# A change to a kernel

A Trainium2 kernel in raw Bass. Each change is traced through the code before it is run; then its result is given, and at the end why.

## The inputs

From the reference program:

~~~python
kernel_name = 'mk_xattn_ffn_d2_seqx_r4_6aefb0'
~~~

The reference program's inputs, by name, type and shape:

~~~text
x: float32 [8, 112, 256]
ctx_1024: float32 [8, 375, 256]
mask_SxS2_fk0: float32 [112, 375]
L0_xattn_w_q: float32 [256, 256]
L0_xattn_b_q: float32 [256]
L0_xattn_w_kv: float32 [256, 512]
L0_xattn_b_kv: float32 [512]
L0_xattn_w_out: float32 [256, 256]
L0_xattn_b_out: float32 [256]
L0_ffn_centroids: float32 [8, 256]
L0_ffn_Wp: float32 [256, 256]
L0_ffn_bp: float32 [256]
L0_ffn_W1: float32 [8, 256, 1024]
L0_ffn_b1: float32 [8, 1024]
L0_ffn_W2: float32 [8, 1024, 256]
L0_ffn_b2: float32 [8, 256]
L1_xattn_Wq: float32 [256, 256]
L1_xattn_Wkv: float32 [512, 256]
L1_xattn_Wout: float32 [256, 256]
L1_ffn_w1: float32 [1024, 256]
L1_ffn_conv_w: float32 [1024, 1, 3]
L1_ffn_conv_b: float32 [1024]
L1_ffn_w2: float32 [256, 1024]
~~~

## The kernel

This version passes the check below. Parts that the changes do not touch are left out, as marked.

~~~python
import concourse.bass as bass
from concourse import mybir
from contextlib import ExitStack
F32 = mybir.dt.float32
F32R = mybir.dt.float32r
BF16 = mybir.dt.bfloat16
I32 = mybir.dt.int32
U32 = mybir.dt.uint32
ALU = mybir.AluOpType
ACT = mybir.ActivationFunctionType
AX = mybir.AxisListType
B, S, D = 8, 112, 256
# ... lines 13 to 32 left out
def xattn_ffn_kernel(nc, x, ctx, mask, w_q0, b_q0, w_kv0, b_kv0, w_out0, b_out0, centroids, w_p, b_p,
# ... lines 34 to 39 left out
        return scope[-1].enter_context(nc.psum_tensor(name, list(shape), dt))
    phase_sems = []
    past_sems = []
    def sem(name):
        phase_sems.append(nc.alloc_semaphore(name))
        return phase_sems[-1]
    def begin_phase():
        if past_sems:
            nc.clear_and_free_semaphores(list(past_sems))
        past_sems.clear()
        past_sems.extend(phase_sems)
        phase_sems.clear()
    def end_phase():
        scope.pop()
    xn_rows = nc.dram_tensor("xn_rows", (T, D), F32)
    y_slots = nc.dram_tensor("y_slots", (NT * 128, D), F32)
    ct_dram = nc.dram_tensor("ct_dram", (B, 128, 2 * DC * SKP), F32)
    with main:
        x_sb = sb("x_sb", [S, B, D])
        ident = sb("ident", [128, 128])
        ones = sb("ones", [128, 128])
        xn = sb("xn", [S, B, D])
        w_ud = sb("w_ud", [128, 2 * D * FC])
        wu = w_ud[:, 0:FC * D].rearrange("p (c k) -> p c k", c=FC)
        wd = w_ud[:, FC * D:2 * FC * D].rearrange("p (c k) -> p c k", c=DC)
        wmean = sb("wmean", [128, 2])
        slot = sb("slot", [S, 2, B], U32)
        share = sb("share", [S, 2, B])
        wp_x = sb("wp_x", [128, DC, D + E])
        bp_x = sb("bp_x", [S, D + E])
        cen = sb("cen", [E, D])
        b1_nat = sb("b1_nat", [E * FC, 128])
        w_raw = sb("w_raw", [128, 4, DC, D])
        mask_sb = sb("mask_sb", [S, SK])
        w2_all = sb("w2_all", [128, E, FC * D])
        b1_t = sb("b1_t", [128, E, FC])
        cen_s = sb("cen_s", [E, 4])
        cen_c = sb("cen_c", [E, D])
        cen_t = sb("cen_t", [128, DC, E])
        cen_t2 = sb("cen_t2", [128, DC, E])
        cn = sb("rt_cn", [S, E])
        ncn1 = sb("rt_ncn1", [S, E])
        y_junk = sb("rt_y_junk", [S, D])
        nsq = sb("rt_nsq", [S, B])
        floor = sb("rt_floor", [S, B])
        root = sb("rt_root", [S, B])
        at = 0
        yx = w_ud[0:S, at:at + B * (D + E)].rearrange("p (b n) -> p b n", b=B)
        at += B * (D + E)
        y_xnt = w_ud[:, at:at + 4 * DC * S].rearrange("p (i c s) -> p i c s", i=4, c=DC)
        at += 4 * DC * S
        wp_t = w_ud[:, at:at + DC * D].rearrange("p (c d) -> p c d", c=DC)
        at += DC * D
        bp_t = w_ud[:, at:at + DC * S].rearrange("p (c s) -> p c s", c=DC)
        xn_kept = nc.alloc_semaphore("xn_kept")
        setup = ExitStack()
        scope.append(setup)
        with setup:
# ... lines 98 to 104 stand in the diff
                    nc.gpsimd.memset(ones[:], 1.0).then_inc(id_zero, 1)
                    pool.wait_ge(id_zero, 1)
                    nc.gpsimd.affine_select(out=ident[:], in_=ident[:], compare_op=ALU.not_equal, fill=1.0,
                                            base=0, pattern=[[-1, 128]], channel_multiplier=1).then_inc(id_done, 1)
        end_phase()
        def chain(name):
            s = sem(name)
            n = [0]
            def bind(eng):
                def link(ins):
                    n[0] += 1
                    ins.then_inc(s, 1)
                    eng.wait_ge(s, n[0])
                return link
            return bind
        def load_w2(sp, e, done):
            sp.dma_start(w2_all[:, e].rearrange("p (c d) -> p c d", c=FC),
                         w_2[e].rearrange("(c p) d -> p c d", p=128)).then_inc(done, 16)
        def attention_layer(tag, scale, sources, transposed, x_from, bias_q, bias_kv, bias_out, mask):
            st = ExitStack()
            scope.append(st)
            with st:
                wr = sb(f"{tag}_wr", [128, 2, 4, DC, D], F32R)
                qz = sb(f"{tag}_qz", [128, 2, 2, DC, T], F32R)
                kp = sb(f"{tag}_kp", [128, 2, 2, DC, SKP], F32R)
                first = x_from is not None
                w2_flat = w2_all[:].rearrange("p e n -> p (e n)")
                lent_to = [2 * FC * D]
                def lent(rows, n):
                    lent_to[0] += n
                    return w2_flat[0:rows, lent_to[0] - n:lent_to[0]]
                if first:
                    ctx_sb = lent(KP, 3 * KC * D).rearrange("p (i c d) -> p i c d", i=3, c=KC)
                    ct_raw = sb(f"{tag}_ct_raw", [128, DC, SK])
                ct_bufs = 1 if first else 2
                ct_all = sb(f"{tag}_ct", [128, ct_bufs, 2, DC, SKP], F32R)
                vx = lent(KP, 2 * KC * H * 32).rearrange("p (i c h d) -> p i c h d", i=2, c=KC, h=H)
                es = lent(S, 2 * 4 * SKP).rearrange("p (i r n) -> p i r n", i=2, r=4)
                et = lent(KP, 2 * KC * 4 * S).rearrange("p (i c n) -> p i c n", i=2, c=KC)
                mx = sb(f"{tag}_mx", [S, 2, 4])
                shift = sb(f"{tag}_shift", [S, 2, 4])
                avs = lent(128, 2 * 4 * S).rearrange("p (i n) -> p i n", i=2)
                if first:
                    k_raw = sb(f"{tag}_k_raw", [128, DC, SKP])
                    ot_raw = sb(f"{tag}_ot_raw", [128, DC * S])
                else:
                    k_raw = lent(128, DC * SKP).rearrange("p (c n) -> p c n", c=DC)
                    ot_raw = lent(128, DC * S)
                rsum = sb(f"{tag}_rsum", [S, H])
                o_sb = sb(f"{tag}_o", [S, H, DH])
                ot = sb(f"{tag}_ot", [128, 2, DC * S], F32R)
                stats = sb(f"{tag}_stats", [S, B, 6])
                mv = sb(f"{tag}_mv", [S, B, 2])
                var = sb(f"{tag}_var", [S, B])
                power = sb(f"{tag}_power", [S, B])
                rstd = sb(f"{tag}_rstd", [S, B])
                tick = sb(f"{tag}_tick", [1, 4])
                side = sb(f"{tag}_side", [128, 2])
                if first:
                    xnt = sb(f"{tag}_xnt", [128, 2, DC, HALF], F32R)
                    qp = sb(f"{tag}_qp", [128, 2, DC, HALF], F32R)
                else:
                    xnt, qp = xh
                    back = w2_flat[0:S, 0:2 * B * D].rearrange("p (j b d) -> p j b d", j=2, b=B)
                if mask is None:
# ... lines 170 to 232 left out
                y_xt_out = sem(f"{tag}_y_xt_out")
                y_ps = sem(f"{tag}_y_ps")
                y_out = sem(f"{tag}_y_out")
                y_sq = sem(f"{tag}_y_sq")
                y_floor = sem(f"{tag}_y_floor")
                y_root = sem(f"{tag}_y_root")
                h_max = sem(f"{tag}_h_max")
                h_floor = sem(f"{tag}_h_floor")
                h_recip = sem(f"{tag}_h_recip")
                h_scale = sem(f"{tag}_h_scale")
                h_round = sem(f"{tag}_h_round")
                h_quant = sem(f"{tag}_h_quant")
                h_hi = sem(f"{tag}_h_hi")
                conv_in = sem(f"{tag}_conv_in")
                fw_out = sem(f"{tag}_fw_out")
                NQ = 4 * B
                keys0, values0 = [("k", 0, 0), ("k", 0, 1)], [("v", 0, 0), ("v", 0, 1)]
                queries0 = [("xt", 0, 0), ("xt", 0, 1), ("q", 0, 0), ("q", 0, 1)]
                if first:
                    order = [("ct", 0, 0), ("ct", 0, 1), ("bias",)] + queries0[:2] + keys0 + queries0[2:] + values0
                    order += [("bv",), ("bo",)]
                else:
                    order = [("wt", 1), ("wt", 0), ("wt", 2), ("wt", 3)] + [("fw", q) for q in range(3)] + keys0 + values0
                    order += [("fw", q) for q in range(3, 8)] + queries0
                    order += [("k", 1, 0), ("k", 1, 1), ("v", 1, 0), ("v", 1, 1)]
                late = 0 if first else 4
                ahead = 1 if first else 2
                parts = (0, 4, B) if first else (0, 3, 4, B)
                for t in range(-1, NQ + 4):
                    b, g = divmod(t, 4)
                    step = [("et", t, kc) for kc in range(KC)] + [("av", t - 1)]
                    step = [u for u in step if 0 <= u[1] < NQ]
                    work = [[("v", b + 1, 0)], [("avt", b - 1), ("k", b + 1, 0)], [("ot", b - 1), ("v", b + 1, 1), ("k", b + 1, 1)],
                            [("ct", b + 2, 0), ("ct", b + 2, 1), ("y", b - 1)]][g]
                    order += step + [u for u in work if 0 <= u[1] < B and (u[0] not in "kv" or u[1] >= ahead)]
                    order += {2: [("xt", 1, 0), ("xt", 1, 1)], 3: [("q", 1, 0)], 4: [("q", 1, 1)]}.get(t - late, [])
                    if first:
                        order += {14: [("wp",)], 15: [("cen",)], 18: [("fold",)]}.get(t, [])
                    else:
                        order += {24: [("h", 0)], 25: [("h", 1)]}.get(t, [])
                order = [u for u in order if first or u[0] != "ct"]
                place = {u: i for i, u in enumerate(order)}
                def bank(*unit):
                    return ring[place[unit] % 4]
                def wait_free(pe, *unit):
                    if place[unit] >= 4:
                        pe.wait_ge(ring_read[place[unit] % 4], place[unit] // 4)
                def wait_filled(eng, *unit):
                    eng.wait_ge(ring_filled[place[unit] % 4], place[unit] // 4 + 1)
                def wait_read(eng, *unit):
                    eng.wait_ge(ring_read[place[unit] % 4], place[unit] // 4 + 1)
                def is_filled(*unit):
                    return ring_filled[place[unit] % 4]
                def is_read(*unit):
                    return ring_read[place[unit] % 4]
                def columns(b):
                    return slice(b * S, (b + 1) * S)
                def head_sorted(t, e):
                    return t.rearrange("p (n e r d) -> p n e r d", e=2, r=4, d=DH)[:, :, e]
# ... lines 292 to 298 stand in the diff
                            sp.dma_start(ctx_sb[:, b % 3], ctx[b].rearrange("(c p) d -> p c d", p=KP))\
                                .then_inc(ctx_in[b % 3], 16)
                        def keep_context(b):
                            if b:
                                sp.wait_ge(ct_lo, 2 * b)
                            else:
                                wait_read(sp, "ct", 0, 0)
                                wait_read(sp, "ct", 0, 1)
                                sp.wait_ge(filled, 3)
                            sp.dma_start(ct_dram[b], ct_all[:, 0].rearrange("p i c n -> p (i c n)").bitcast(F32)).then_inc(ct_kept, 16)
                        def load_x(half):
                            bs = slice(4 * half, 4 * half + 4)
                            sp.dma_start(x_sb[:, bs], x_from.rearrange("b s d -> s b d")[:, bs]).then_inc(x_in[half], 16)
                        if first:
                            load_x(0)
                            load_ctx(0)
                            sp.dma_start(w_raw[:, 1], sources[1]).then_inc(w_in[1], 16)
                            sp.dma_start(b_row[:, 0:D], bias_q.rearrange("(o n) -> o n", o=1)).then_inc(b_in, 16)
                            sp.dma_start(b_row[:, D:3 * D], bias_kv.rearrange("(o n) -> o n", o=1)).then_inc(b_in, 16)
                            sp.dma_start(w_raw[:, 0], sources[0]).then_inc(w_in[0], 16)
                            for which in (2, 3):
                                sp.dma_start(w_raw[:, which], sources[which]).then_inc(w_in[which], 16)
                            load_x(1)
                            sp.dma_start(bo[:], bias_out.rearrange("(o n) -> o n", o=1)
                                         .broadcast_to([S, D])).then_inc(bo_in, 16)
                        if first:
                            load_ctx(1)
                            load_ctx(2)
                            sp.dma_start(wp_x[:, :, 0:D], w_p.rearrange("(c p) n -> p c n", p=128)).then_inc(small_in, 16)
                            sp.dma_start(bp_x[:, 0:D], b_p.rearrange("(o n) -> o n", o=1).broadcast_to([S, D]))\
                                .then_inc(small_in, 16)
                            sp.dma_start(cen[:], centroids).then_inc(small_in, 16)
                            sp.dma_start(b1_nat[:], b_1.rearrange("e (c p) -> (e c) p", p=128)).then_inc(small_in, 16)
                            for b in range(B):
                                if b == 2:
                                    for e in range(2):
                                        load_w2(sp, e, w2_first)
                                keep_context(b)
                                if b + 3 < B:
                                    load_ctx(b + 3)
                            for lo, hi in ((0, 4), (4, 7), (7, B)):
                                sp.wait_ge(y_normal, hi)
                                sp.dma_start(xn_rows.rearrange("(b s) d -> s b d", s=S)[:, lo:hi], xn[:, lo:hi]).then_inc(xn_kept, 16)
                            sp.wait_ge(w2_first, 32)
                            sp.wait_ge(ct_kept, 16 * B)
                            sp.wait_ge(small_in, 64)
                        else:
                            sp.dma_start(cw[:], conv_w.rearrange("(c p) o k -> p c (o k)", p=128)).then_inc(conv_in, 16)
                            sp.dma_start(cb[:], conv_b.rearrange("(c p) -> p c", p=128),
                                         allow_slow_non_contiguous=True).then_inc(conv_in, 16)
                            sp.wait_ge(conv_in, 32)
                    @block.gpsimd
                    def _(pool):
                        g_ = nc.gpsimd
                        def context(b, c):
                            wait_read(pool, "ct", b, c)
                            wait_filled(pool, "k", b - 1, 1)
                            wait_filled(pool, "v", b - 1, 1)
                            pool.wait_ge(ct_kept, 16 * b)
# ... lines 358 to 395 left out
                        def next_quantized(b):
# ... lines 397 to 399 left out
                            g_.tensor_scalar(xr[:, b], xr[:, b], NR, dq[:, 0, b:b + 1], ALU.subtract, ALU.mult).then_inc(h_quant, 1)
                        def norms(part, lo, hi):
# ... lines 402 to 404 left out
                            g_.tensor_tensor(root[:, lo:hi], floor[:, lo:hi], power[:, lo:hi], ALU.pow).then_inc(y_root, 1)
# ... lines 406 to 411 left out
                        def gather(b):
                            for j in range(2):
                                g_.indirect_dma_start(
                                    out=back[:, j, b], out_offset=None, in_=y_slots[:],
                                    in_offset=bass.IndirectOffsetOnAxis(ap=slot[:, j, b:b + 1], axis=0))\
                                    .then_inc(back_in[b], 16)
                        if not first:
                            load_turned(0)
                            for b in range(4):
                                gather(b)
                            load_turned(1)
                        g_.memset(power[:], -0.5).then_inc(filled, 1)
                        if first:
                            g_.memset(ct_all[:, 0, :, :, SK:SKP].bitcast(F32), 0.0).then_inc(filled, 1)
                            g_.memset(vx[:, :, :, :, DH:32], 1.0).then_inc(filled, 1)
                        pool.wait_ge(filled, 1)
                        deviation(0)
                        if not first:
                            deviation(1)
                            for b in range(4, B):
                                gather(b)
                        for t in range(-1, NQ + 4):
                            b, g = divmod(t, 4)
                            if t == late:
                                deviation(len(parts) - 2)
                            if g == 0 and 0 <= b and b + 2 < B and not first:
                                load_turned(b + 2)
                            if g == 1:
                                if ahead <= b + 1 < B:
                                    keys(b + 1, 0)
                                if b >= 1 and mask is None:
                                    biased(b - 1)
                            if g == 2:
                                if b >= 1:
                                    output(b - 1)
                                if ahead <= b + 1 < B:
                                    keys(b + 1, 1)
                            if g == 3 and b + 2 < B and first:
                                context(b + 2, 0)
                                context(b + 2, 1)
                            if g == 0 and b >= 2:
                                next_deviation(b - 2)
                                if not first:
                                    next_normal(b - 2)
                            if g == 2 and b >= 2 and not first:
                                next_quantized(b - 2)
                            if first and t == 13:
                                pool.wait_ge(cen_ss, 1)
                                g_.tensor_scalar(cen_s[:, 1:2], cen_s[:, 0:1], 1e-14, None, ALU.max).then_inc(cen_pow, 1)
                                pool.wait_ge(cen_pow, 1)
                                g_.tensor_tensor(cen_s[:, 3:4], cen_s[:, 1:2], power[0:E, 0:1], ALU.pow).then_inc(cen_pow, 1)
                                pool.wait_ge(cen_pow, 2)
                                g_.tensor_scalar(cen_s[:, 2:3], cen_s[:, 3:4], 0.95, 1.0, ALU.mult, ALU.min).then_inc(cen_pow, 1)
                            if first and t == 17:
                                pool.wait_ge(cen_turned, 1)
                                g_.tensor_tensor(cen_t2[:], cen_t[:], cen_t[:], ALU.mult).then_inc(cen_sq, 1)
                        if first:
                            next_deviation(B - 1)
                            norms(0, 0, 4)
                            norms(1, 4, B - 1)
                            norms(2, B - 1, B)
                    @block.scalar
                    def _(act):
                        a = nc.scalar
                        def weight(n, which):
                            if transposed:
                                wait_filled(act, "wt", which)
                                src = bank("wt", which)[:, 0:DC * D]
                            else:
                                act.wait_ge(w_in[which], 16)
                                src = w_raw[:, which].rearrange("p c d -> p (c d)")
                            dst = wr[:, 0, which].rearrange("p c d -> p (c d)")
                            if which < 2:
                                for e in range(2):
                                    a.activation(by_row_group(dst, e), head_sorted(src, e), ACT.Copy).then_inc(w_hi, 1)
                            else:
                                a.activation(dst, src, ACT.Copy).then_inc(w_hi, 2)
                        def context(b, c):
                            wait_filled(act, "ct", b, c)
                            if b == 0:
                                a.activation(ct_all[:, 0, 0, c, 0:SK], bank("ct", b, c)[:, 0:SK], ACT.Copy).then_inc(ct_first, 1)
                                return
                            if b >= 2:
                                act.wait_ge(ct_lo, 2 * (b - 2) + c + 1)
                            a.activation(ct_raw[:, c], bank("ct", b, c)[:, 0:SK], ACT.Copy).then_inc(is_read("ct", b, c), 1)
                        def keys(b, m):
                            wait_filled(act, "k", b, m)
                            src = bank("k", b, m)[:, 0:SKP]
                            if b > ahead:
                                act.wait_ge(k_lo, 2 * (b - 1 - ahead) + m + 1)
                            dst, done = (k_raw[:, m], is_read("k", b, m)) if b >= ahead else (kp[:, b, 0, m], k_first)
                            if mask is None:
                                a.activation(dst, src, ACT.Identity, bias=b_col[:, DC + m:DC + m + 1]).then_inc(done, 1)
                            else:
                                a.activation(dst, src, ACT.Copy).then_inc(done, 1)
                        def values(b, n):
                            wait_filled(act, "v", b, n)
                            if b >= 2:
                                wait_filled(act, "av", 4 * (b - 2) + 3)
                            chunks = (2, 1)[n]
                            dst = vx[:, b % 2, 2 * n:2 * n + chunks, :, 0:DH].rearrange("p c h d -> p (c h) d")
                            src = bank("v", b, n)[0:KP, 0:chunks * D].rearrange("p (h d) -> p h d", d=DH)
                            a.activation(dst, src, ACT.Copy).then_inc(is_read("v", b, n), 1)
                        def normal(half, c):
                            wait_filled(act, "xt", half, c)
                            if half:
                                wait_filled(act, "q", 0, 1)
                            a.activation(xnt[:, 0, c], bank("xt", half, c)[:, 0:HALF], ACT.Copy).then_inc(xt_hi, 1)
                        def queries(half, m):
                            wait_filled(act, "q", half, m)
                            src = bank("q", half, m)[:, 0:HALF]
                            if half:
                                act.wait_ge(qz_even, 2 * m + 2)
                                act.wait_ge(qz_odd, 2 * m + 2)
                            if mask is None:
                                a.activation(qp[:, 0, m], src, ACT.Identity, bias=b_col[:, m:m + 1]).then_inc(q_hi, 1)
                            else:
                                a.activation(qp[:, 0, m], src, ACT.Copy).then_inc(q_hi, 1)
                        def odd_heads(half, m):
                            act.wait_ge(side_out, 1)
                            cols = slice(half * HALF, (half + 1) * HALF)
                            act.wait_ge(q_hi, DC * half + m + 1)
# ... lines 534 to 696 left out
                    @block.vector
# ... lines 698 to 939 left out
                    @block.tensor
                    def _(pe):
# ... lines 942 to 1095 left out
                        def turned_h(c):
                            pe.wait_ge(h_quant, B // 2)
# ... lines 1098 to 1259 left out
        def experts_phase(next_weights):
            st = ExitStack()
            scope.append(st)
            with st:
# ... lines 1264 to 1283 left out
                end_tile = sb("rt_end_tile", [S, E])
                first_tile = sb("rt_first_tile", [S, E])
                at_slot = sb("rt_at_slot", [S, B, E])
                at_pair = sb("rt_at_pair", [S, 2, B, E])
                slot_f = sb("rt_slot_f", [S, 2, B])
                tile_f = sb("rt_tile_f", [S, 2 * B])
                place_f = sb("rt_place_f", [S, 2 * B])
                token_in = sb("rt_token_in", [S, 2 * B, 2, NT + 1], BF16)
                source = sb("rt_source", [128, NT], U32)
                tile_of_i = sb("rt_tile_of_i", [S, 2 * B, NT + 1], I32)
                row_of_i = sb("rt_row_of_i", [S, 2 * B, NT + 1], I32)
                past = sb("rt_past", [1, NT, E])
                expert_f = sb("rt_expert_f", [1, NT])
                expert = sb("rt_expert", [1, NT], I32)
                w1_s = sb("w1_s", [128, 3, DC, F])
                xg = sb("ex_xg", [128, 3, D])
                xg_t = sb("ex_xg_t", [128, 2, D])
                h_t = sb("ex_h_t", [128, 2, FC, 128])
                y_sb = sb("ex_y_sb", [128, 2, D])
                wsum = sb("wsum", [128, 2])
                wrec = sb("wrec", [128, 2])
                scratch = sb("ex_scratch", [S, 2, B, D])
                at_place = scratch[:, 0, 0:4].rearrange("p b d -> p (b d)").bitcast(BF16).rearrange("p (n i) -> p n i", i=128)
                n_of = 2 * B * (NT + 1)
                tail = scratch[:, 1, 4:B].rearrange("p b d -> p (b d)")
                tile_of = tail[:, 0:n_of].rearrange("p (n i) -> p n i", n=2 * B)
                in_tile = scratch[:, 0, 4:6].rearrange("p b d -> p (b d)")[:, 0:n_of].rearrange("p (n i) -> p n i", n=2 * B)
                row_of = tail[:, n_of:2 * n_of].rearrange("p (n i) -> p n i", n=2 * B)
                hb = [pb(f"ex_h{i}", (128, 1024)) for i in range(2)]
                yb = [pb(f"ex_y{i}") for i in range(2)]
                tb = [pb(f"ex_t{i}") for i in range(2)]
                w2_in = sem("ex_w2_in")
                b2_in = sem("ex_b2_in")
                flat_out = sem("ex_flat_out")
                counted = sem("ex_counted")
                consts_out = sem("ex_consts_out")
                pair_ready = sem("rt_pair_ready")
                root2_ready = sem("rt_root2_ready")
                chosen_out = sem("rt_chosen_out")
                rank_ps = sem("rt_rank_ps")
                place_out = sem("rt_place_out")
                source_ps = sem("rt_source_ps")
                source_out = sem("rt_source_out")
                slot_out = sem("rt_slot_out")
                expert_out = sem("rt_expert_out")
                w1_in = [sem(f"ex_w1_in{i}") for i in range(3)]
                xg_in = [sem(f"ex_xg_in{i}") for i in range(3)]
                xg_ps = sem("ex_xg_ps")
                xg_out = sem("ex_xg_out")
                b1_out = sem("ex_b1_out")
                h_ps = sem("ex_h_ps")
                h_out = sem("ex_h_out")
                e_ps = sem("ex_e_ps")
                e_out = sem("ex_e_out")
                e_stored = [sem(f"ex_e_stored{i}") for i in range(2)]
                ffn_in = sem("ex_ffn_in")
                next_in = sem("ex_next_in")
                ws_out = sem("ex_ws_out")
                ws_ps = sem("ex_ws_ps")
# ... lines 1343 to 1349 stand in the diff
                            load_w2(sp, e, w2_in)
                        sp.dma_start(b2_all[:], b_2.rearrange("(o e) d -> o e d", o=1)
                                     .broadcast_to([128, E, D])).then_inc(b2_in, 16)
                        def load_w1(i):
                            at = sp.value_load(expert[0:1, i:i + 1], min_val=0, max_val=E - 1)
                            sp.dma_start(w1_s[:, i % 3], w_1[bass.ds(at, 1)].rearrange("o (c p) f -> p (o c) f", p=128))\
                                .then_inc(w1_in[i % 3], 16)
                        sp.wait_ge(expert_out, 1)
                        for i in range(NT):
                            if i == 1:
                                sp.dma_start(wu, w_up.rearrange("(c p) k -> p c k", p=128)).then_inc(ffn_in, 16)
                                sp.dma_start(wd, w_down.rearrange("(c p) k -> p c k", p=128)).then_inc(ffn_in, 16)
                            if i == 8:
                                for which in range(4):
                                    sp.dma_start(w_raw[:, which], next_weights[which]).then_inc(next_in, 16)
                                sp.dma_start(mask_sb[:], mask).then_inc(next_in, 16)
                            if i + 3 < NT:
                                sp.wait_ge(h_ps, 2 * i + 2)
                                load_w1(i + 3)
                            sp.wait_ge(e_out, i + 1)
                            sp.dma_start(y_slots[i * 128:(i + 1) * 128], y_sb[:, i % 2]).then_inc(e_stored[i % 2], 16)
                        sp.wait_ge(next_in, 80)
                        sp.wait_ge(e_stored[0], 16 * ((NT + 1) // 2))
                        sp.wait_ge(e_stored[1], 16 * (NT // 2))
                    @block.gpsimd
                    def _(pool):
                        g = nc.gpsimd
                        g.memset(power[:], 0.5).then_inc(flat_out, 1)
                        g.iota(whole["expert_no"][:], pattern=[[0, B], [1, E]], base=0, channel_multiplier=0).then_inc(counted, 1)
                        pool.wait_ge(counted, 1)
                        g.tensor_copy(real["expert_no"][:], whole["expert_no"][:]).then_inc(consts_out, 1)
                        g.memset(earlier[:], 1.0).then_inc(flat_out, 1)
                        g.memset(lower[:], 1.0).then_inc(flat_out, 1)
                        g.memset(ones_b[:], 1.0).then_inc(flat_out, 1)
                        g.memset(chosen[:, B], 0.0).then_inc(flat_out, 1)
                        g.iota(whole["tile_no"][:], pattern=[[1, NT], [0, E]], base=0, channel_multiplier=0).then_inc(counted, 1)
                        g.iota(whole["place_no"][:], pattern=[[1, 128]], base=0, channel_multiplier=0).then_inc(counted, 1)
                        g.iota(whole["row_no"][:], pattern=[[0, 1]], base=0, channel_multiplier=1).then_inc(counted, 1)
                        for j in range(2):
                            g.iota(row_of_i[:, j * B:(j + 1) * B], pattern=[[S, B], [0, NT + 1]], base=0, channel_multiplier=0)\
                                .then_inc(counted, 1)
                        g.iota(tile_of_i[:], pattern=[[0, 2 * B], [1, NT + 1]], base=0, channel_multiplier=0)\
                            .then_inc(counted, 1)
                        pool.wait_ge(flat_out, 5)
                        g.affine_select(out=earlier[:], in_=earlier[:], compare_op=ALU.is_gt, fill=0.0, base=0,
                                        pattern=[[1, S]], channel_multiplier=-1).then_inc(consts_out, 1)
                        g.affine_select(out=lower[:], in_=lower[:], compare_op=ALU.is_ge, fill=0.0, base=0,
                                        pattern=[[1, E], [-1, E]], channel_multiplier=0).then_inc(consts_out, 1)
                        pool.wait_ge(counted, 7)
                        g.tensor_copy(tile_of, tile_of_i[:]).then_inc(consts_out, 1)
                        g.tensor_copy(row_of, row_of_i[:]).then_inc(consts_out, 1)
                        for n in ("tile_no", "place_no", "row_no"):
                            g.tensor_copy(real[n][:], whole[n][:]).then_inc(consts_out, 1)
                        pool.wait_ge(xn_kept, 48)
                        pool.wait_ge(source_out, 1)
                        for i in range(NT):
                            if i >= 3:
                                pool.wait_ge(xg_ps, i - 2)
                            g.indirect_dma_start(out=xg[:, i % 3], out_offset=None, in_=xn_rows[:],
# ... lines 1409 to 1414 left out
                    @block.scalar
# ... lines 1416 to 1434 left out
                    @block.vector
# ... lines 1436 to 1563 left out
                    @block.tensor
# ... lines 1565 to 1619 left out
                        for i in range(NT):
                            if i + 2 < NT:
                                turn(i + 2)
                            if i + 1 < NT:
                                up(i + 1)
                            down(i)
            end_phase()
        def bit_ffn_phase():
            st = ExitStack()
            scope.append(st)
            with st:
                HB = B // 2
                stats = sb("bf_stats", [S, 6])
                mv = sb("bf_mv", [S, 2])
                var = sb("bf_var", [S, 1])
                rstd = sb("bf_rstd", [S, 1])
                power = sb("bf_power", [S, 1])
                conv = sb("bf_conv", [128, 2, HB, S])
                hs = sb("bf_hs", [128, FC, T])
                hr = sb("bf_hr", [128, 4, HALF], I32)
                hq = sb("bf_hq", [128, FC, T], BF16)
                peak = sb("bf_peak", [S, B, FC])
                diag = sb("bf_diag", [S, B, S])
                tick = sb("bf_tick", [1, 1])
                pt = pb("bf_t", (128, 1024))
                pu = [pb(f"bf_u{i}") for i in range(3)]
                pa = [pb(f"bf_a{i}") for i in range(2)]
                pr = [pb("bf_r"), pa[1]]
                pd = [[pt[:, at:at + D] for at in (0, 512, D, 512 + D)], [pu[0], pu[1], pu[2], pa[0]]]
                stats_out = sem("bf_stats_out")
                var_out = sem("bf_var_out")
                mv_out = sem("bf_mv_out")
                power_out = sem("bf_power_out")
                rstd_out = sem("bf_rstd_out")
                xn_out = sem("bf_xn_out")
                xq_out = sem("bf_xq_out")
                xr_out = sem("bf_xr_out")
                xh_out = sem("bf_xh_out")
                t_ps = sem("bf_t_ps")
                t_hi = sem("bf_t_hi")
                t_lo = sem("bf_t_lo")
                u_ps = sem("bf_u_ps")
                c_mid = sem("bf_c_mid")
                c_left = sem("bf_c_left")
                c_right = sem("bf_c_right")
                s_out = sem("bf_s_out")
                m_out = sem("bf_m_out")
                a_ps = sem("bf_a_ps")
                a_out = sem("bf_a_out")
                dg = sem("bf_dg")
                r_ps = sem("bf_r_ps")
                hr_out = sem("bf_hr_out")
                hq_out = sem("bf_hq_out")
                d_ps = sem("bf_d_ps")
                d_out = sem("bf_d_out")
                stored = sem("bf_stored")
                link_dve = chain("bf_dve_chain")
                def batches(half):
                    return range(HB * half, HB * half + HB)
# ... lines 1679 to 1685 stand in the diff
                            sp.wait_ge(d_out, hi)
                            sp.dma_start(out.rearrange("b s d -> s b d")[:, lo:hi], x_sb[:, lo:hi]).then_inc(stored, 16)
                        sp.wait_ge(stored, 48)
                    @block.gpsimd
                    def _(pool):
                        g = nc.gpsimd
                        g.memset(power[:], -0.5).then_inc(power_out, 1)
                        pool.wait_ge(power_out, 1)
                        pool.wait_ge(mv_out, 1)
                        g.tensor_scalar(var[:], mv[:, 1:2], LN_EPS, None, ALU.add).then_inc(var_out, 1)
                        pool.wait_ge(var_out, 1)
                        g.tensor_tensor(rstd[:], var[:], power[:], ALU.pow).then_inc(rstd_out, 1)
                        pool.wait_ge(rstd_out, 1)
                        g.tensor_scalar(xn[:, B - 1], x_sb[:, B - 1], mv[:, 0:1], rstd[:, 0:1], ALU.subtract, ALU.mult)\
                            .then_inc(xn_out, 1)
                        pool.wait_ge(xq_out, 1)
                        g.tensor_scalar(xr[:, B - 1], xn[:, B - 1], rs[:, 0, B - 1:B], NR, ALU.mult, ALU.add).then_inc(xr_out, 1)
                        pool.wait_ge(xr_out, 1)
                        g.tensor_scalar(xr[:, B - 1], xr[:, B - 1], NR, dq[:, 0, B - 1:B], ALU.subtract, ALU.mult).then_inc(xh_out, 1)
                    @block.scalar
                    def _(act):
                        a = nc.scalar
                        a.activation(tick[:], ones[0:1, 0:1], ACT.Silu)
                        def upper():
                            act.wait_ge(t_ps, 1)
                            a.activation(xh[1][:, 0], pt[:].rearrange("p (c n) -> p c n", c=2)[:, :, 0:HALF], ACT.Copy).then_inc(t_hi, 1)
                        def middle(half, j):
                            n = FC * half + j
                            act.wait_ge(u_ps, n + 1)
                            if n >= 2:
                                act.wait_ge(s_out, n - 1)
                            a.activation(conv[:, n % 2].rearrange("p b s -> p (b s)"), pu[n % 3][:, 0:HALF], ACT.Identity,
                                         bias=cb[:, j:j + 1], scale=cw[:, j, 1:2]).then_inc(c_mid, 1)
                        def silu(half, j):
                            n = FC * half + j
                            act.wait_ge(c_right, n + 1)
                            a.activation(hs[:, j, columns(half)], conv[:, n % 2].rearrange("p b s -> p (b s)"),
                                         ACT.Silu).then_inc(s_out, 1)
                        def rounded(half, j):
                            n = FC * half + j
                            act.wait_ge(hr_out, n + 1)
                            a.activation(hq[:, j, columns(half)], hr[:, n % 4], ACT.Copy).then_inc(hq_out, 1)
                        def diagonal(half):
                            act.wait_ge(a_out, half + 1)
                            for b in batches(half):
                                last = a.activation(diag[:, b], ident[0:S, 0:S], ACT.Identity, scale=rs[:, 1, b:b + 1])
                            last.then_inc(dg, 1)
                        for half in range(2):
                            middle(half, 0)
                            for j in range(FC):
                                if j + 1 < FC:
                                    middle(half, j + 1)
                                silu(half, j)
                                if half == 0 and j == 3:
                                    upper()
                                if half and j == 3:
                                    diagonal(0)
                                if half and j >= 6:
                                    rounded(0, j - 6)
                        rounded(0, 2)
                        diagonal(1)
                        for j in range(3, FC):
                            rounded(0, j)
                        for j in range(FC):
                            rounded(1, j)
                    @block.vector
                    def _(dve):
                        link = link_dve(dve)
                        v = nc.vector
                        def moments():
                            link(v.bn_stats(stats[:], x_sb[:, B - 1]))
                            v.bn_aggr(mv[:], stats[:]).then_inc(mv_out, 1)
                        def scales(which, bs, wide_am, am_of):
                            link(v.tensor_reduce(am[:, which, bs], wide_am, AX.X, ALU.max, apply_absolute_value=True))
                            link(v.tensor_scalar(am[:, which, bs], am[:, which, bs], 1e-5, None, ALU.max))
                            link(v.reciprocal(rs[:, which, bs], am[:, which, bs]))
                            link(v.tensor_scalar(dq[:, which, bs], am[:, which, bs], wmean[0:S, am_of:am_of + 1], 1.0 / 127.0,
                                                 ALU.mult, ALU.mult))
                            return v.tensor_scalar(rs[:, which, bs], rs[:, which, bs], 127.0, None, ALU.mult)
                        def last_scales():
                            dve.wait_ge(xn_out, 1)
# ... lines 1767 to 1827 left out
                    @block.tensor
                    def _(pe):
                        def turned():
                            pe.wait_ge(xh_out, 1)
# ... lines 1832 to 1938 left out
~~~

## The check

Each version is built for the chip and then run in the instruction-level simulator with its race detector on. The run must end, and the outputs must be finite and agree with the reference within bounds. A version can fail by a data race, a semaphore race, a deadlock, NaN or inf, wrong values, a read of memory that it has not written, or a refusal by the build. The simulator fills memory that was never written with NaN and refuses most reads of bytes that still belong to an earlier tile.

## Change 1, to the kernel above

~~~diff
--- before.py
+++ after.py
@@ -98,7 +98,7 @@
             id_zero = sem("id_zero")
             id_done = sem("id_done")
             begin_phase()
-            with nc.Block() as block:
+            with nc.Block(no_gpsimd_drain=True) as block:
                 @block.gpsimd
                 def _(pool):
                     nc.gpsimd.memset(ident[:], 0.0).then_inc(id_zero, 1)
@@ -292,7 +292,7 @@
                 def by_row_group(t, e):
                     return t.rearrange("p (n r e d) -> p n r e d", r=4, e=2, d=DH)[:, :, :, e]
                 begin_phase()
-                with nc.Block() as block:
+                with nc.Block(no_gpsimd_drain=True) as block:
                     @block.sync
                     def _(sp):
                         def load_ctx(b):
@@ -1343,7 +1343,7 @@
                 wq_out = sem("ex_wq_out")
                 link_dve = chain("ex_dve_chain")
                 begin_phase()
-                with nc.Block() as block:
+                with nc.Block(no_gpsimd_drain=True) as block:
                     @block.sync
                     def _(sp):
                         for e in range(2, E):
@@ -1679,7 +1679,7 @@
                 def columns(half):
                     return slice(half * HALF, (half + 1) * HALF)
                 begin_phase()
-                with nc.Block() as block:
+                with nc.Block(no_gpsimd_drain=True) as block:
                     @block.sync
                     def _(sp):
                         for lo, hi in ((0, HB), (HB, HB + 2), (HB + 2, B)):
~~~

### Trace

1. Four hunks, each replacing `nc.Block()` by `nc.Block(no_gpsimd_drain=True)`.
   - Hunk 1: the setup block; `ident`, `ones`, `id_zero`, `id_done`.
   - Hunk 2: the block of `attention_layer`; GpSimd's tiles, gathers and that phase's semaphores.
   - Hunk 3: the block of `experts_phase`; iotas, constants, indirect gathers into `xg`.
   - Hunk 4: the block of `bit_ffn_phase`; the last batch's normalisation and quantisation.
   
   No shape, index, bank or byte count changes, so no space sum is needed.

2. What the removed drain could order. `begin_phase` runs `nc.clear_and_free_semaphores(list(past_sems))` and then makes the current list past. At the setup call `past_sems` is empty, and it becomes [`id_zero`, `id_done`]. At the first attention call those two are cleared. The clear therefore falls one block after the last use, with only the end of the earlier block between them.

3. Setup, run by hand. `memset(ident)` increments `id_zero`, and `memset(ones)` increments it as well. The printed `pool.wait_ge(id_zero, 1)` after two increments looks short: can one memset satisfy it alone? Line 105 is printed, but lines beside it are outside the hunk, and the unchanged code passes; both memsets and the `affine_select` sit on GpSimd. The diff does not alter this wait, so it is set aside here.

4. The end of setup: `affine_select(out=ident[:] ...).then_inc(id_done, 1)` is the last printed GpSimd instruction, and no `wait_ge(id_done, ...)` follows before `end_phase()`. Is its completion observed by anyone? Not by a wait in the printed lines. The Trainium skill's PSUM page says a sequencer instruction waits only for earlier instructions to be dispatched, and that a standalone barrier needs its increment on a drain. If the barrier at the block's end is semaphores alone, GpSimd can announce its arrival while the eight cores still write `ident`. The clear of `id_done` from step 2 may then not be ordered with the increment. Open, and the leading suspicion.

5. Same place, data side. `ident` and `ones` are read later: the scalar engine reads `ones[0:1, 0:1]` and `ident[0:S, 0:S]` in the last phase, and transposes need `ident` early. `id_done` is in the cleared list, so a later block cannot use it. Without a drain the first reader of `ident` has no named edge. This would be a data race, but the clear precedes those reads in the program.

6. Attention block. GpSimd's late work in the first layer is `norms`, whose last op increments `y_root`; printed consumers are left out. The `xn` stores run on sync behind `sp.wait_ge(y_normal, hi)`, and `y_normal` depends on normalisation that needs the roots. In the second layer, gathers increment `back_in[b]` by 16, and the rows they deliver feed the residual input. The waits themselves are left out, so nothing is concluded there.

7. Experts block. GpSimd gathers `xg[:, i % 3]` for i = 0, a middle i, and NT-1; from i = 3 it waits `xg_ps >= i - 2`. The final gather must land before the final tile is turned, multiplied, and stored under `sp.wait_ge(e_out, i + 1)`. Sync then waits both `e_stored` counts before leaving. That chain closes the gathers through data, provided the left-out PE wait on `xg_in` exists. `tile_of` and `row_of` feed the routing.

8. Final block. GpSimd's last op increments `xh_out`, and PE's `turned` has `pe.wait_ge(xh_out, 1)`. The results end in `sp.wait_ge(stored, 48)`. This GpSimd tail is closed by a real wait.

9. Weighing. Hunk 4 closes in print, and hunk 3 mostly closes through the stores. Hunk 1 has the one GpSimd instruction whose completion no printed wait sees, and its semaphore is cleared before the next block. The remaining doubt is whether the block's closing barrier itself waits for GpSimd's compute to finish; the Trainium skill does not say what this option leaves. On the printed lines the edge from `affine_select` to the clear may be gone. The expected first fault is a semaphore race on `id_done`, ahead of a data race on `ident`; a pass remains quite possible if the barrier covers compute.

Verdict before the run: it fails with a semaphore race (chance of passing: 47 in 100).

### Result

The version failed with a data race.

~~~text
RaceCondition: Single-core race (core 0)
READ(ident) without proper synchronization with prior op WRITE(ident) which is Pool instruction #8, but this READ is only synchronized with Pool instructions through #5.
Prior Instruction I-55 :  PL TensorScalarAffineSelect out=[dt.float32@ident_set:[[128, 128], [1, 128]]] in=[R[Pool_val_1065353216_56], dt.float32@ident_set:[[128, 128], [1, 128]]] base=0 pattern=[[-1, 128]] channel_multiplier=1 compare_op=AluOpType.not_equal fill_value=nan  update:S[id_done]++1
Current Instruction I-1220 : DVE TensorReduce out=[dt.float32@a0_side_set:[[2, 128], [1, 2]]] in=[dt.float32@ident_set:[[128, 128], [16, 2], [32, 4], [1, 16]]] op=AluOpType.add axis=AxisListType.XY  update:S[a0_side_out]++1
~~~

## Trying a fix

Steps 4 and 5 found this fault, as a data race on `ident`: Pool instruction #8 is the `affine_select` incrementing `id_done`, and I-1220, DVE's `TensorReduce` into `a0_side`, is synchronized only through #5. Hunk 1 removed the drain; Pool must see both memsets and `id_done` before leaving.

~~~diff
--- before.py
+++ after.py
@@ -104,7 +104,8 @@
                     nc.gpsimd.memset(ident[:], 0.0).then_inc(id_zero, 1)
                     nc.gpsimd.memset(ones[:], 1.0).then_inc(id_zero, 1)
-                    pool.wait_ge(id_zero, 1)
+                    pool.wait_ge(id_zero, 2)
                     nc.gpsimd.affine_select(out=ident[:], in_=ident[:], compare_op=ALU.not_equal, fill=1.0,
                                             base=0, pattern=[[-1, 128]], channel_multiplier=1).then_inc(id_done, 1)
+                    pool.wait_ge(id_done, 1)
         end_phase()
         def chain(name):
~~~

Two memsets make `id_zero` 2 and `affine_select` makes `id_done` 1, so neither wait can hang. Pool reaches the block's end only after `ident` and `ones` are written, which orders later reads and the clear. The other three drains stay off. `h_quant` ends above its printed wait, but `xh_out` follows it in Pool order. The main risk is a left-out consumer in the attention or experts block that relied on the drain. Chance of passing: 85 in 100.

The patched version read memory that it had not written, or went out of bounds.

~~~text
RuntimeError: Attempt to read data for sbuf tensor rt_root (id: 31) accessed memory that's partially uninitialized
~~~

### A second try, on top of the first

The run shows the first fault gone and another, hidden one: `rt_root` (id: 31) is read while partly unwritten. The message names no reader. Its printed writer is GpSimd's `norms`. In the first layer `norms(0, 0, 4)`, `norms(1, 4, B - 1)` and `norms(2, B - 1, B)` close Pool's program, each incrementing `y_root`, with no wait after the last. Hunk 2 removed the drain there, so Pool can leave with `root[:, 7:8]` pending; likely a left-out read of `root` in `experts_phase` then comes too early. A repair can make Pool observe `y_root` at 3 before the barrier; waiting at the producer covers every later reader. The second layer ends alike: `next_quantized` runs for batches 0 to 6, seven `h_quant` increments, while printed `turned_h` waits for four, so it gets the same closure.

~~~diff
--- before.py
+++ after.py
@@ -472,4 +472,7 @@
                             norms(1, 4, B - 1)
                             norms(2, B - 1, B)
+                            pool.wait_ge(y_root, 3)
+                        else:
+                            pool.wait_ge(h_quant, B - 1)
                     @block.scalar
                     def _(act):
~~~

Pool's arrival now follows its last write of `root` in the first layer and of `xr` in the second, so both are complete for the next block. Three `norms` calls give 3, and t = 10, 14 to 34 give seven `h_quant` increments, so neither wait should hang; `norms` and `next_quantized` are partly left out, which leaves a small risk on the counts. A left-out reader elsewhere, or the experts block's end, may still need the drain. Chance of passing: 80 in 100.

The patched version passed the check.

The run confirms that Pool's waits cure both faults with all four drains left off. No run tested the `h_quant` or `id_zero` wait alone, and the patched version was not run on a chip. The read of `root` in `experts_phase`, and counts of one per call, were guesses at left-out lines; the pass bears out that 3 and 7 are reached. For the data, the `h_quant` wait may be order beyond need, since `turned` waits for `xh_out`, a later Pool result; it also puts those increments before the next `begin_phase` clears `h_quant`. The patch gives up Pool's early arrival at the end of three blocks.

## Why change 1 failed

The rule behind both faults is that Pool's place in its program is not completion: a completion holds back what waits on its semaphore, not the next Pool instruction, as the Trainium skill's GPSIMD page says. With plain `nc.Block()` the drain at the block's end covered the last write of `ident` in setup and the last write of `root` in the first attention layer.

The second fault has the same rule with a different outcome. Here the reader arrived before the first write of those bytes had happened and met bytes never written, and the simulator stopped on those rather than reporting a race. A wait in Pool's own queue, before the block's end, lets every later engine inherit the order.

A chip would carry the same hazard: `ident` could be read before it is finished. How often that happens is not run.

The trace in hindsight. Step 4 found the right write, but steps 5 and 9 ranked it wrongly. Step 5 says "the clear precedes those reads", and step 9 puts the semaphore race on `id_done` first. This assumed, unchecked, that program position decides which fault the checker names, and that the clear counts as a race. What was certain was the unobserved write of `ident`, which later engines read, as in `a.activation(diag[:, b], ident[0:S, 0:S], ...)`. Whether the checker would also have flagged the clear is not run.

Step 6 named `norms` as GpSimd's late work and left the waits open, but it turned to `y_normal`, which it said "depends on normalisation that needs the roots". No printed line shows that dependence, and the first try's run read `rt_root` partly unwritten. The question to ask was which wait sees the third `y_root` increment; in the printed lines none does.

Step 9's "the one GpSimd instruction whose completion no printed wait sees" is false. No printed wait reaches 2 on `id_zero`, 3 on `y_root` or 7 on `h_quant` either. Whether the wait for 2 on `id_zero`, which step 3 set aside, was needed is not run.

Step 8's reading of `xh_out` holds: the tensor engine waits for it.

To carry over. When a change drops the GpSimd drain at a block's end, list the last GpSimd writes of each block and find, ahead of each later read, a wait or an explicit drain that sees the completion of that write or, where it is a compute instruction's and not a gather's, of a later GpSimd compute instruction. A result that later engines read without such a wait or drain is a data race, or a read of unwritten memory, whatever also happens to its semaphore.
